# A change to a kernel

A Trainium2 kernel in raw Bass. Each change is traced through the code before it is run; then its result is given, and at the end why.

## The inputs

The reference program's inputs, by name, type and shape:

~~~text
x: float32 [2, 256, 256]
ctx_768: float32 [2, 4096, 192]
mask_BxS_bf1: bool [2, 256]
mask_BxS2_bf1: bool [2, 4096]
L0_xattn_Wq: float32 [256, 256]
L0_xattn_bq: float32 [256]
L0_xattn_Wk: float32 [192, 256]
L0_xattn_bk: float32 [256]
L0_xattn_Wv: float32 [192, 256]
L0_xattn_bv: float32 [256]
L0_xattn_Wo: float32 [256, 256]
L0_xattn_bo: float32 [256]
L0_attn_Uq: float32 [8, 32, 32]
L0_attn_Vq: float32 [8, 32, 32]
L0_attn_bq: float32 [8, 32]
L0_attn_Uk: float32 [8, 32, 32]
L0_attn_Vk: float32 [8, 32, 32]
L0_attn_bk: float32 [8, 32]
L0_attn_Uv: float32 [8, 32, 32]
L0_attn_Vv: float32 [8, 32, 32]
L0_attn_bv: float32 [8, 32]
L0_ffn_gate_w: float32 [16, 256]
L0_ffn_w1: float32 [16, 256, 128]
L0_ffn_w3: float32 [16, 256, 128]
L0_ffn_w2: float32 [16, 128, 256]
L1_xattn_Wq: float32 [256, 128]
L1_xattn_Wk: float32 [192, 128]
L1_xattn_Wv: float32 [192, 256]
L1_xattn_W_film_in: float32 [256, 512]
L1_xattn_b_film_in: float32 [512]
L1_xattn_W_film_out: float32 [256, 512]
L1_xattn_b_film_out: float32 [512]
L1_xattn_g_norm_in: float32 [256]
L1_xattn_b_norm_in: float32 [256]
L1_xattn_g_norm_out: float32 [256]
L1_xattn_b_norm_out: float32 [256]
L1_xattn_g_ffn: float32 [256]
L1_xattn_b_ffn: float32 [256]
L1_xattn_W1: float32 [256, 1024]
L1_xattn_b1: float32 [1024]
L1_xattn_W2: float32 [1024, 256]
L1_xattn_b2: float32 [256]
L1_xattn_log_dt: float32 [256]
L1_xattn_A_re: float32 [256, 64]
L1_xattn_A_im: float32 [256, 64]
L1_xattn_C_re: float32 [256, 64]
L1_xattn_C_im: float32 [256, 64]
L1_xattn_D_skip: float32 [256]
L1_xattn_mod_gate: float32 []
L1_attn_W_Q: float32 [8, 256, 32]
L1_attn_W_K: float32 [8, 256, 32]
L1_attn_W_V: float32 [8, 256, 32]
L1_attn_W_G: float32 [256, 256]
L1_attn_W_O: float32 [256, 256]
L1_attn_gn_weight: float32 [256]
L1_attn_gn_bias: float32 [256]
L1_ffn_W: float32 [32, 256, 256]
L1_ffn_b: float32 [32, 256]
L1_ffn_ids: int32 [8]
L1_ffn_weights: float32 [8]
~~~

## The kernel

This version passes the check below. Parts that the changes do not touch are left out, as marked.

~~~python
import math
import numpy as np
import concourse.bass as bass
from concourse import mybir
F32 = mybir.dt.float32
BF16 = mybir.dt.bfloat16
F32R = mybir.dt.float32r
I32 = mybir.dt.int32
U8 = mybir.dt.uint8
BYTES = {F32: 4, F32R: 4, BF16: 2, I32: 4, U8: 1}
ALU = mybir.AluOpType
ACT = mybir.ActivationFunctionType
# ... lines 13 to 17 left out
NB = 2
S = 256
T = NB * S
NT = T // P
S2 = 4096
H0, D0 = 16, 16
BLK = 512
NBB = S2 // BLK
NBLK = NB * NBB
NH = NB * H0
NCH = S2 // P
# ... lines 29 to 37 left out
    def up(self, ins, by=1):
        self.n += by
        return ins.then_inc(self.sem, by)
    def at(self, n):
        return self.sem, self.base + n
# ... lines 43 to 73 left out
def build(nc, ins, out):
    pe, act, dve, pool, sp = nc.tensor, nc.scalar, nc.vector, nc.gpsimd, nc.sync
# ... lines 76 to 83 left out
    def phase_begins(at=None):
# ... lines 85 to 108 left out
    bank = nc.alloc_psum_tensor("bank", [P, 8, 512], F32)
# ... lines 110 to 114 left out
    xn = sb("xn", [P, NT, D])
    xT = sb("xT", [P, 2, T])
# ... lines 117 to 133 left out
        ident_made.up(pool.affine_select(out=ident[:, :], in_=ident[:, :], compare_op=ALU.not_equal, fill=1.0,
                                         base=0, pattern=[[-1, P]], channel_multiplier=1))
# ... lines 136 to 161 left out
    def turn_scalar(k, banks=(0, 1)):
        for kt in range(2):
            act.wait_ge(*turned.at(2 * k + kt + 1))
            xT_made.up(act.copy(xT[:, kt, :], bank[:, banks[kt], :]))
# ... lines 166 to 179 left out
    NSTATE, LA, LB = 64, 32, 8
    W2S = 2 * NSTATE
    HALVINGS = 10
    LATER = END - 2 * S2 * 4 - 4 * 4 * DC * 4
    below = spot[0]
    spot[0] = LATER
    Bp = [sb(f"Bp{c}", [P, 4, LB, 32]) for c in "ri"]
    spot[0] = END - 2 * S2 * 4
    Ap = [sb(f"Ap{c}", [P, 4, LA, 32]) for c in "ri"]
# ... lines 189 to 239 left out
    def s4_scalar():
        for k, dst in enumerate(s4_dst):
# ... lines 242 to 244 left out
            s4T_made.up(act.copy(dst[:, :], bank[:, 7, k % 4 * P:(k % 4 + 1) * P]))
# ... lines 246 to 249 left out
    ks = [None, sb("ks1", [P, S2], F32R)]
    spot[0] = LATER + 2 * 4 * LB * 32 * 4
    qs = [sb(f"qs{j}", [P, S], F32R) for j in range(3)]
    nmax = sb("nmax", [P, 2, P], F32R)
    assert spot[0] <= END - 2 * S2 * 4
    spot[0] = END - S2 * 4
    kfirst = sb("kfirst", [P, S2], F32R)
# ... lines 257 to 285 left out
    k_parts_d = nc.dram_tensor("k_parts_d", [NB * D, 2, S2], F32).ap()
    k1_parts_d = nc.dram_tensor("k1_parts_d", [NB * P, 2, S2], F32).ap()
# ... lines 288 to 321 left out
        for name, at, n in WEIGHTS:
# ... lines 323 to 375 left out
    def keys_scalar():
# ... lines 377 to 381 left out
        def split_turned(n):
# ... lines 383 to 386 left out
            c_high.up(act.copy(ch[j][:, :], bank[:, 0, :]))
            c_high.up(act.copy(c2[j][0:DCM, :], bank[0:DCM, 1, :]))
        def copy_values(n, h):
# ... lines 390 to 393 left out
            v_copied.up(act.copy(V[:, c0:c0 + 2, :, 0:D0], bank[:, 5, :].rearrange("p (c h d) -> p c h d", c=2, h=H0)))
        def key_high(n, m):
# ... lines 396 to 400 left out
            else:
                kh_done.up(act.copy(kparts[n % 2][:, m, 0, :], bank[:, 2 + m, :]))
        act.wait_ge(*w_in_f.at(16 * 9))
        w_high.up(act.copy(w1h[:, :], wraw1[:, :]))
        w_high.up(act.copy(w2h[:, :], wraw2[:, :]))
        split_turned(0)
        act.wait_ge(*bias_in.at(32))
        for n in range(NBLK):
# ... lines 409 to 412 left out
            if n in (3, 4):
                act.wait_ge(*turned.at(n - 2))
                xT_made.up(act.copy(xT[:, n - 3, :], bank[:, 7, :]))
# ... lines 416 to 444 left out
    def keys_vector():
# ... lines 446 to 488 left out
        for n in range(NBLK):
# ... lines 490 to 504 left out
            if n == 1:
                norm_apply(xn, x)
# ... lines 507 to 512 left out
    def keys_tensor():
# ... lines 514 to 522 left out
        def turn_tokens(kt):
# ... lines 524 to 527 left out
            for i in range(NT):
                t = pe.transpose(bank[:, 7, i * P:(i + 1) * P], xn[:, i, kt * P:(kt + 1) * P], ident[:, :])
            turned.up(t)
        def queries(mt):
# ... lines 532 to 535 left out
            for kt in range(2):
                t = pe.matmul(bank[:, 7, :], wq[:, kt, mt * P:(mt + 1) * P], xT[:, kt, :], start=(kt == 0), stop=(kt == 1))
# ... lines 538 to 629 left out
    ks[0] = sb("ks0", [P, S2], F32R)
    s1, s2 = (sb(n, [P, 4, LA // 4, 32]) for n in ("s1", "s2"))
    assert spot[0] <= kparts_at + 2 * 3 * 2 * BLK * 4
    pT = sb("pT", [P, 8, 2 * S])
    sums = sb("sums", [P, NP_ - 1, P])
# ... lines 635 to 662 left out
    place = {what: at for at, what in enumerate(passing)}
    def powers_pool():
# ... lines 665 to 703 left out
        keep(Ap[0][:, :, 0, :], AR)
        keep(Ap[1][:, :, 0, :], AI)
        keep(Bp[0][:, :, 1, :], a[0][:, :])
        keep(Bp[1][:, :, 1, :], a[1][:, :])
        gps.then(pool.memset(Bp[0][:, :, 0, :], 1.0))
        gps.then(pool.memset(Bp[1][:, :, 0, :], 0.0))
# ... lines 710 to 714 left out
        def extend(pw, m, cur):
            zb = [q[:, :].rearrange("p (q a g) -> p q a g", q=4, a=1).to_broadcast([P, 4, min(m, LA // 4), 32]) for q in zz[cur]]
            for lo in range(0, m, LA // 4):
                n = min(m, LA // 4)
# ... lines 719 to 722 left out
        for m in (2, 4):
            cur = square(cur)
            extend(Bp, m, cur)
        for m in (1, 2, 4, 8, 16):
            cur = square(cur)
            extend(Ap, m, cur)
        powers_made.up(pool.tensor_scalar(Bp[1][:, :, :, :], Bp[1][:, :, :, :], -1.0, 0.0, ALU.mult, ALU.add))
# ... lines 730 to 737 left out
        at = place[p, "rows"]
# ... lines 739 to 750 left out
        at = place[p, "rows"]
# ... lines 752 to 781 left out
    def heads_tensor():
# ... lines 783 to 864 left out
        def project_batch(b):
# ... lines 866 to 869 left out
            for i in (2 * b, 2 * b + 1):
                for kt in range(2):
                    t = pe.matmul(bank[:, 3, i % 2 * D:(i % 2 + 1) * D], xT[:, kt, i * P:(i + 1) * P], wo[:, kt, :],
# ... lines 873 to 877 left out
        for p in range(NP_):
            for j in range(16):
                scores(p, j)
                for what in ahead(p, j):
                    if what[1] != "rows":
                        pass_on(*what)
                weigh_half(16 * p + j)
                for what in ahead(p, j):
                    if what[1] == "rows":
                        pass_on(*what)
# ... lines 888 to 901 left out
    def heads_scalar():
# ... lines 903 to 908 left out
        def sum_out(p):
# ... lines 910 to 912 left out
            oT_copied.up(act.copy(oT[:, :], bank[:, 7, :]))
# ... lines 914 to 921 left out
        xT_made.up(act.copy(xT[:, :, S:2 * S], bank[:, 1, :].rearrange("p (k n) -> p k n", k=2)))
    def heads_vector():
# ... lines 924 to 959 left out
        def add_batch(b):
            if b == 0:
                dve.wait_ge(*turned.at(3))
                xT_made.up(dve.tensor_copy(xT[:, :, 0:S], bank[:, 1, :].rearrange("p (k n) -> p k n", k=2)))
# ... lines 964 to 989 left out
    m8, mrow = sb("m8", [P, NB * S2 // P], U8), sb("mrow", [P, NB * S2 // P])
# ... lines 991 to 1004 left out
    mask_d = nc.dram_tensor("mask_d", [NB, S2], F32).ap()
# ... lines 1006 to 1012 left out
    def expert_high(e):
        j = e % WB
        act.wait_ge(*w_in[j].at(48 * (e // WB + 1)))
        wh_split.up(act.copy(w13p[j][:, 0, :, :, :], w13[j][:, :, :, :]))
        wh_split.up(act.copy(w2p[j][:, 0, :], w2e[j][:, :]))
# ... lines 1018 to 1082 left out
    def low_tensor():
        pe.wait_ge(*ln_made.at(4 * 2))
        turn_tensor(tokens_of(xn))
# ... lines 1086 to 1095 left out
        for m in range(2):
            pe.wait_ge(*xT_made.at(5 + m))
            for k in range(2):
                for h in range(4):
                    r = slice(h * DA, (h + 1) * DA)
                    t = pe.matmul(bank[r, 4 + 2 * m + k, :], lowW[r, k, m, :], xT[r, m, :], start=True, stop=True)
                low_up.up(t)
        for i in range(NT):
            for m in range(2):
                for h in range(4):
                    r, at = slice(h * DA, (h + 1) * DA), (2 * i + m) * DA
                    t = pe.matmul(bank[:, h, at:at + DA], xT[r, m, i * P:(i + 1) * P], lowW[r, 2, m, :],
# ... lines 1108 to 1196 left out
    def low_scalar():
# ... lines 1198 to 1200 left out
        lowW_copied.up(act.copy(lowW[:, :, :, :].rearrange("p c m d -> p (c m d)"), bank[:, 2, 0:6 * DA]))
# ... lines 1202 to 1211 left out
        vA_made.up(act.copy(vA[:, :, :, :].rearrange("p i (m h) d -> p h (i m) d", m=2),
                            bank[:, 0:4, 0:S].rearrange("p h (n d) -> p h n d", d=DA)))
        act.wait_ge(*wv_turned.at(1))
        wvT_made.up(act.copy(wvT[:, :, :].rearrange("p k c -> p (k c)"), bank[:, 5, 0:2 * DC]))
        wvT_made.up(act.copy(gwT[:, :, :].rearrange("p a b -> p (a b)"), bank[:, 5, 2 * DC:2 * DC + 2 * NE]))
        def copy_maxima(b, at):
            act.wait_ge(*mA_turned.at(b + 1))
            mT_made.up(act.copy(mT[:, b * S:(b + 1) * S], bank[:, at, 0:S]))
# ... lines 1220 to 1236 left out
        for k in range(2):
            act.wait_ge(*wvf_made.at(k + 1))
            wvf_copied.up(act.copy(wvf1[:, k, :], bank[:, 6 + k, :]))
    def low_vector():
        norm_stats(x)
        norm_apply(xn, x)
# ... lines 1243 to 1308 left out
    def moe_tensor():
        film_products(1, 4, (0,))
        pe.wait_ge(*ln_made.at(4 * 3))
        turn_tensor(tokens_of(xn))
        film_products(1, 4, (1,))
        pe.wait_ge(*xT_made.at(8))
        for i in range(NT):
            for kt in range(2):
                t = pe.matmul(bank[:, 7, i * NE:(i + 1) * NE], xT[:, kt, i * P:(i + 1) * P], gwT[:, kt, :],
                              start=(kt == 0), stop=(kt == 1))
        lg_made.up(t)
        def up(e):
            b0 = 2 * (e % 3)
            pe.wait_ge(*wh_split.at(2 * e + 1))
            pe.wait_ge(*wl_split.at(2 * e + 1))
            if e >= 3:
                pe.wait_ge(*hid_done.at(e - 2))
            for k in range(2):
                for n, (wp, xp) in enumerate(PRODUCTS):
                    for kt in range(2):
                        t = pe.matmul(bank[:, b0 + k, :], w13p[e % WB][:, wp, k, kt, :], xTp[:, xp, kt, :],
                                      start=(n == 0 and kt == 0), stop=(n == 2 and kt == 1))
            gu_made.up(t)
# ... lines 1332 to 1357 left out
    def moe_scalar():
        norm_scalar(2)
        def copy_film(k):
            act.wait_ge(*wvf_made.at(3 + k))
            wvf_copied.up(act.copy(wvf2[:, k, :], bank[0:DCM, 4 + k, :]))
        copy_film(0)
        for kt in range(2):
            act.wait_ge(*turned.at(2 * 3 + kt + 1))
            xT_made.up(act.copy(xT[:, kt, :], bank[:, kt, :]))
            xh_split.up(act.copy(xTp[:, 0, kt, :], bank[:, kt, :]))
# ... lines 1368 to 1376 left out
        def high(e):
# ... lines 1378 to 1380 left out
            hh_split.up(act.copy(hidp[e % 3][:, 0, :], hid[e % 2][:, :]))
# ... lines 1382 to 1389 left out
    def moe_vector():
        norm_vector(xn, x)
# ... lines 1392 to 1414 left out
        vec.then(dve.tensor_tensor(weight[:, :, :], prob[:, :, 0:NE], rest[:, :, 0:NE], ALU.subtract))
        for i in range(NT):
            vec.do(dve.tensor_scalar(weight[:, i, :], weight[:, i, :], den[:, i:i + 1], None, ALU.mult))
        vec.wait()
        def times_gate(e):
            dve.wait_ge(*gate_done.at(e + 1))
            if e >= 2:
                dve.wait_ge(*hh_split.at(e - 1))
            hid_done.up(dve.tensor_tensor(hid[e % 2][:, :], bank[:, 2 * (e % 3) + 1, :], gate[e % 2][:, :], ALU.mult))
        def low(e):
            dve.wait_ge(*hh_split.at(e + 1))
            hl_split.up(dve.tensor_tensor(hidp[e % 3][:, 1, :], hid[e % 2][:, :], hidp[e % 3][:, 0, :], ALU.subtract))
        def add(e):
            if e:
                dve.wait_ge(*y_added.at(NT * e))
            for i in range(NT):
                if i % 2 == 0:
                    dve.wait_ge(*y_made.at(2 * e + i // 2 + 1))
                y_added.up(dve.scalar_tensor_tensor(x[:, i, :], bank[:, 6 + i // 2, (i % 2) * D:(i % 2 + 1) * D],
                                                    weight[:, i, e:e + 1], x[:, i, :], ALU.mult, ALU.add))
        for e in range(2):
            times_gate(e)
            low(e)
        for e in range(NE):
            if e + 2 < NE:
                times_gate(e + 2)
            add(e)
            if e + 2 < NE:
                low(e + 2)
        dve.wait_ge(*y_added.at(NT * NE))
    run(moe_sync, moe_vector, moe_pool, moe_scalar, moe_tensor)
    phase_ends()
    phase_ends()
    H1, D1, KTOP = 4, 32, 32
    MASK_ROW = 3 * D1
    NROW1 = MASK_ROW + 1
    NTL, NGRP = NB * 2 * H1, NB * 2
    xkeep_d = nc.dram_tensor("xkeep_d", [2, P, NT, D], F32).ap()
    K_d = nc.dram_tensor("K_d", [S, D], F32).ap()
    film_in, tabs_in, vecs_in, ff_in, ff2_in, KT_in = (flag(n) for n in (
        "film_in", "tabs_in", "vecs_in", "ff_in", "ff2_in", "KT_in"))
    phase_begins()
    HID = 4 * D
    MT = HID // P
    NAMES = ("g_norm_out", "b_norm_out", "D_skip", "b2")
    K1s = [sb(f"K1s{h}", [P, S2], F32R) for h in range(H1)]
    ahead_top = spot[0]
    spot[0] = ahead_top - H1 * S2 * 4
    tabs = sb("tabs", [P, 4, 2, S])
    wvf1, wvf2 = sb("wvf1_", [P, 2, 2 * D]), sb("wvf2_", [DCM, 2, 2 * D])
    gb = sb("gb", [P, 2, 2 * D])
    vecs = sb("vecs", [P, len(NAMES), D])
    W1 = sb("W1", [P, 2, HID])
    xh = sb("xh", [P, NT, D])
    c0T = [sb("c0T1", [P, T]), sb("c0T2", [DCM, T])]
    W2 = sb("W2", [P, MT, D])
    xt = sb("xt", [P, NT, D])
    KT = sb("KT", [P, 2, D])
    mgate = sb("mgate", [P, 1])
    b1 = sb("b1", [P, MT])
    gcol = sb("gcol", [P, 2, 2])
    assert spot[0] <= ahead_top
    spot[0] = ahead_top
    qs1 = sb("qs1", [P, NB * H1, S], F32R)
    total = [sb("total0", [P, S2])]
    work = [sb(f"work{i}", [P, S2]) for i in range(3)]
    prepared = spot[0]
    spot[0] = prepared - S2 * 4
    xt_, xh_, norm_in = sb("xt_", [P, NT, D]), sb("xh_", [P, NT, D]), sb("norm_in", [P, 2, D])
    assert spot[0] <= prepared
    spot[0] = LATER + 2 * 4 * LB * 32 * 4
    wq1, wq3 = sb("wq1", [P, 2, P]), sb("wq3", [P, 2 * H1, 3, D1])
    assert spot[0] <= END - 2 * S2 * 4
    spot[0] = prepared
    k1_in = [[flag(f"k1_in{h}{k}") for k in range(4)] for h in range(H1)]
    wq1_in, norm_in_in, wq3_made, qone_made, q1_made, q1_high, q1_low, xh_made1, x_kept = (flag(n) for n in (
        "wq1_in", "norm_in_in", "wq3_made", "qone_made", "q1_made", "q1_high", "q1_low", "xh_made1", "x_kept"))
    def load_keys1(b, h, k):
        cols = slice(k * 1024, (k + 1) * 1024)
        r = slice(b * P + h * D1, b * P + (h + 1) * D1)
# ... lines 1495 to 1515 stand in the diff
            load_keys1(0, 0, k)
        for k, n in enumerate(("g_norm_in", "b_norm_in")):
            norm_in_in.up(sp.dma_start(norm_in[:, k, :], row("L1_xattn_" + n).to_broadcast([P, D])), 16)
        for h in range(1, H1):
            for k in range(4):
                load_keys1(0, h, k)
        sp.wait_ge(*xh_made1.at(2))
        for k, a in enumerate((xt_, xh_)):
            x_kept.up(sp.dma_start(xkeep_d[k], a[:, :, :]), 16)
    def prep_pool():
        qone_made.up(pool.memset(qs1[MASK_ROW:NROW1, :, :].bitcast(F32), 1.0))
        pool.wait_ge(*wq1_in.at(16))
        pool.wait_ge(*qone_made.at(1))
        wq3_made.up(pool.tensor_scalar(wq3[:, :, :, :], wq1[:, :, :].rearrange("p k (h a d) -> p (k h) a d", h=H1, a=1)
                                       .to_broadcast([P, 2 * H1, 3, D1]), 1.0, 0.0, ALU.mult, ALU.add))
        pool.wait_ge(*norm_in_in.at(32))
        pool.wait_ge(*wq3_made.at(1))
        pool.wait_ge(*ln_made.at(4 * 5))
        xh_made1.up(pool.tensor_tensor(xh_[:, :, :], xh_[:, :, :], norm_in[:, 0:1, :].to_broadcast([P, NT, D]), ALU.mult))
        pool.wait_ge(*xh_made1.at(1))
        xh_made1.up(pool.tensor_tensor(xh_[:, :, :], xh_[:, :, :], norm_in[:, 1:2, :].to_broadcast([P, NT, D]), ALU.add))
    def prep_tensor():
        pe.wait_ge(*ln_made.at(4 * 4))
        turn_tensor(tokens_of(xt_))
        pe.wait_ge(*wq3_made.at(1))
        pe.wait_ge(*xT_made.at(10))
    def query_product(h):
        for kt in range(2):
            t = pe.matmul(bank[0:MASK_ROW, 4 + h, :], wq3[:, kt * H1 + h, :, :].rearrange("p a d -> p (a d)"), xT[:, kt, :],
                          start=(kt == 0), stop=(kt == 1))
        q1_made.up(t)
    def query_high(h):
        act.wait_ge(*q1_made.at(h + 1))
        q1_high.up(act.activation(qs1[0:MASK_ROW, h:NB * H1:H1, :], bank[0:MASK_ROW, 4 + h, :].rearrange("p (b s) -> p b s", b=NB),
                                  ACT.Identity, scale=1.0 / math.sqrt(D1)))
    def query_low(h):
        low = slice(2 * D1, MASK_ROW)
        dve.wait_ge(*q1_high.at(h + 1))
        q1_low.up(dve.scalar_tensor_tensor(qs1[low, h:NB * H1:H1, :], bank[low, 4 + h, :].rearrange("p (b s) -> p b s", b=NB),
                                           1.0 / math.sqrt(D1), qs1[low, h:NB * H1:H1, :], ALU.mult, ALU.subtract))
    def prep_scalar():
        norm_scalar(3)
        turn_scalar(4)
        norm_scalar(4)
    def prep_vector():
        norm_vector(xt_, x)
# ... lines 1562 to 1569 stand in the diff
    LOW, FAR = -3e38, 1e30
    STEEP = 2.0 ** 66
    below = sb("below", [P, S2], BF16)
    minus = sb("minus", [P, P], BF16)
    cand = sb("cand", [P, NG, 8])
    cleft = sb("cleft", [P, NG * 8])
    top = [sb(f"top{j}", [P, KTOP]) for j in range(2)]
    count, steep = sb("count", [P, 1]), sb("steep", [P, 2])
    worst, over = sb("worst", [P, 1]), sb("over", [P, 1])
    over_i = [sb(f"over_i{j}", [1, 1], I32) for j in range(2)]
    ntop, steep_thr = sb("ntop", [P, 2]), sb("steep_thr", [P, 2])
    etop = sb("etop", [P, KTOP])
    ssum, lsum, ebias = (sb(n, [P, 2]) for n in ("ssum", "lsum", "ebias"))
    tm8 = sb("tm8", [P, NT], U8)
    tmask = sb("tmask", [P, NT])
    assert spot[0] <= LATER, spot[0] - LATER
    spot[0] = LATER
    cn = [sb(f"cn{j}", [P, 4, DC]) for j in range(NCN)]
    total += [sb(f"total{i}", [P, S2]) for i in (1, 2)]
    aT = [xT[:, j, :].rearrange("p (c q) -> p c q", c=4) for j in range(2)]
    c0 = xn[:, :, 0:DC]
    ctxn_d = ins["ctx_768"].rearrange("b (c p) d -> b p c d", p=P)
    flagged = dve.alloc_register("flagged")
    minus_made = flag("minus_made")
    cn_in = [flag(f"cn_in{j}") for j in range(NCN)]
    s_made, s_taken, sel, over_made, over_summed, over_in, exact, picked = (flag(n) for n in (
        "s_made", "s_taken", "sel", "over_made", "over_summed", "over_in", "exact", "picked"))
    lsum_made, ebias_made, added, below_made, steep_usual, e_summed = (flag(n) for n in (
        "lsum_made", "ebias_made", "added", "below_made", "steep_usual", "e_summed"))
    late_added = flag("late_added")
    total_turned, aT_made, c0_made, c0_copied, tm_in, tmask_made, c0_turned, c0T_made = (flag(n) for n in (
        "total_turned", "aT_made", "c0_made", "c0_copied", "tm_in", "tmask_made", "c0_turned", "c0T_made"))
    def home(t):
        return total[t // H1 % 3] if t % H1 == 0 else work[(3 * (t // H1) + t % H1 - 1) % 3]
    def nth_added(t):
        return 3 * (t // H1) + t % H1
    LAST = NTL - 1
    LATE = NTL - 2
    def pieces_of(s, k):
        return ([("cut", s - 2, k)] * (2 <= s <= NTL) + [("new", s + 1, k)] * (s + 1 < NTL)
                + [("cut", LAST, k - 1)] * (s == NTL and k > 0))
    order = [("new", 0, k) for k in range(4)]
    for s in range(NTL + 1):
        for k in range(4):
            order += pieces_of(s, k)
    order += [("cut", LAST, 3)]
    nth = {what: at for at, what in enumerate(order)}
    quads = {}
    for grp in range(NGRP - 1):
        first = 4 * grp + 6
        spots = [(first + j // 2, j % 2 * 2) for j in range(NQ)]
        if grp == NGRP - 2:
# ... lines 1622 to 1636 stand in the diff
            cn_in[at % NCN].up(sp.dma_start(cn[at % NCN][:, :, :],
                                            ctxn_d[at // (2 * NQ)][:, at % NQ * 4:at % NQ * 4 + 4, :]), 16)
        for at in range(NCN):
            load_context(at)
        def after_cut(t):
            sp.wait_ge(*s_made.at(nth["cut", t, 3] + 1))
        at = NCN
        for s in range(6, NTL + 1):
            if s < 6 + H1:
                for k in range(4):
                    sp.wait_ge(*s_made.at(nth["cut", s - 2, k] + 1))
                    load_keys1(1, s - 6, k)
            if s == NTL - 1:
                after_cut(LAST - 3)
                for k in range(4):
                    tabs_in.up(sp.dma_start(tabs[:, k, :, :], ins["dft"][k].rearrange("(t p) n -> p t n", p=P)), 16)
            if s == NTL:
                after_cut(LAST - 2)
                film_in.up(sp.dma_start(wvf1[:, :, :], wvf_d[0:P]), 16)
                film_in.up(sp.dma_start(wvf2[:, :, :], wvf_d[P:DC]), 16)
                for k, n in enumerate(("in", "out")):
                    film_in.up(sp.dma_start(gb[:, k, :], row("L1_xattn_b_film_" + n).to_broadcast([P, 2 * D])), 16)
                for k, n in enumerate(NAMES):
                    vecs_in.up(sp.dma_start(vecs[:, k, :], row("L1_xattn_" + n).to_broadcast([P, D])), 16)
            for k in range(4):
                if 4 * s + k in quads:
                    load_context(at)
                    at += 1
        after_cut(LAST - 1)
        sp.wait_ge(*x_kept.at(32))
        film_in.up(sp.dma_start(xh[:, :, :], xkeep_d[1]), 16)
        ff_in.up(sp.dma_start(W1[:, :, :], halves("L1_xattn_W1")), 16)
        after_cut(LAST)
        film_in.up(sp.dma_start(mgate[:, :], ins["L1_xattn_mod_gate"].rearrange("(a n) -> a n", a=1).to_broadcast([P, 1])), 16)
        sp.wait_ge(*K_stored.at(16 * 8))
        KT_in.up(sp.dma_start(KT[:, :, :], K_d.rearrange("(t p) d -> p t d", p=P)), 16)
        while at < NQ * NGRP:
            load_context(at)
            at += 1
        vecs_in.up(sp.dma_start(xt[:, :, :], xkeep_d[0]), 16)
        for k, n in enumerate(("g_ffn", "b_ffn")):
            ff_in.up(sp.dma_start(gcol[:, k, :], ins["L1_xattn_" + n].rearrange("(k p) -> p k", p=P)), 16)
        ff_in.up(sp.dma_start(b1[:, :], ins["L1_xattn_b1"].rearrange("(k p) -> p k", p=P)), 16)
        ff2_in.up(sp.dma_start(W2[:, :, :], halves("L1_xattn_W2")), 16)
    def best_tensor():
        def piece(what, t, k):
            b, qt, h = t // 8, t // H1 % 2, t % H1
            at = nth[what, t, k]
            q = slice(qt * P, (qt + 1) * P)
            b0 = 2 * (at % 3)
            if what == "new" and t < H1 and k == 0:
                pe.wait_ge(*q1_low.at(t + 1))
            if what == "new":
                pe.wait_ge(*k1_in[h][k].at(64 * (b + 1)))
            else:
                pe.wait_ge(*below_made.at(4 * t + k + 1))
            if at >= 3:
                pe.wait_ge(*s_taken.at(at - 2))
            for c in range(2):
                keys = slice((2 * k + c) * 512, (2 * k + c + 1) * 512)
                m = pe.matmul(bank[:, b0 + c, :], qs1[0:NROW1, b * H1 + h, q], K1s[h][0:NROW1, keys],
                              start=True, stop=(what == "new"))
                if what == "cut":
                    m = pe.matmul(bank[:, b0 + c, :], minus[:, :], below[:, keys], start=False, stop=True)
            s_made.up(m)
        def sum_over(t):
            pe.wait_ge(*over_made.at(t + 1))
            if t:
                pe.wait_ge(*over_in.at(t))
            pe.wait_ge(*aT_made.at(total_turned.n))
            over_summed.up(pe.matmul(bank[0:1, 6, 0:1], over[:, :], ones[:, 0:1], start=True, stop=True))
        def turn_quad(grp, n):
            at = NQ * grp + n
            if grp < NGRP - 1:
                pe.wait_ge(*added.at(4 * (3 * grp + 2) + n // 2 + 1))
            else:
                pe.wait_ge(*late_added.at(4 + n // 2 + 1))
            if at:
                pe.wait_ge(*aT_made.at(at))
            pe.wait_ge(*over_in.at(over_summed.n))
            for c in range(4):
                k0 = (4 * n + c) * P
                m = pe.transpose(bank[:, 6, c * P:(c + 1) * P], total[grp % 3][:, k0:k0 + P], ident[:, :])
            total_turned.up(m)
        def weigh_quad(grp, n):
            at = NQ * grp + n
            pe.wait_ge(*aT_made.at(at + 1))
            pe.wait_ge(*cn_in[at % NCN].at(16 * (at // NCN + 1)))
            if n == 0 and grp:
                pe.wait_ge(*c0_copied.at(grp))
            for c in range(4):
                m = pe.matmul(bank[:, 7, grp % 2 * 256:grp % 2 * 256 + DC], aT[at % 2][:, c, :], cn[at % NCN][:, c, :],
                              start=(n == 0 and c == 0), stop=(n == NQ - 1 and c == 3))
            c0_made.up(m)
        pe.wait_ge(*qone_made.at(1))
        query_product(0)
        query_product(1)
        piece("new", 0, 0)
        piece("new", 0, 1)
        query_product(2)
        pe.wait_ge(*q1_low.at(2))
        piece("new", 0, 2)
        piece("new", 0, 3)
        query_product(3)
# ... lines 1741 to 1758 stand in the diff
                turn_quad(*quads[g])
            if g + 1 in quads and g not in quads:
                turn_quad(*quads[g + 1])
        piece("cut", LAST, 3)
        for n in range(NQ):
            turn_quad(NGRP - 1, n)
            if n:
                weigh_quad(NGRP - 1, n - 1)
        weigh_quad(NGRP - 1, NQ - 1)
        for i in range(NT):
            pe.wait_ge(*c0_copied.at(i + 1))
            for k, (lo, n) in enumerate(((0, P), (P, DCM))):
                m = pe.transpose(bank[0:n, 4 + k, i * P:(i + 1) * P], c0[:, i, lo:lo + n], ident[:, :])
                if i == NT - 1:
                    c0_turned.up(m)
    def best_scalar():
        def copy_scores(t, k):
            at = nth["new", t, k]
            b0 = 2 * (at % 3)
            act.wait_ge(*s_made.at(at + 1))
            if t % H1 == 0 and t >= 3 * H1:
                act.wait_ge(*total_turned.at(NQ * (t // H1 - 2)))
            if t == 3:
                act.wait_ge(*x_kept.at(32))
            if t % H1 and nth_added(t) > 3:
                act.wait_ge(*added.at(4 * (nth_added(t) - 4) + k + 1))
            s_taken.up(act.copy(home(t)[:, k * 1024:(k + 1) * 1024], bank[:, b0:b0 + 2, :].rearrange("p c n -> p (c n)")))
        def sum_best(t):
            j = t % 2
            e_summed.up(act.activation(etop[:, :], top[j][:, :], ACT.Exp, bias=ntop[:, j:j + 1], accum_out=ssum[:, j:j + 1]))
        def log_sum(t):
            j = t % 2
            act.wait_ge(*e_summed.at(t + 1))
            lsum_made.up(act.activation(lsum[:, j:j + 1], ssum[:, j:j + 1], ACT.Ln, scale=float(H1)))
        def exp_bias(t):
            j = t % 2
            act.wait_ge(*lsum_made.at(t + 1))
            ebias_made.up(act.activation(ebias[:, j:j + 1], lsum[:, j:j + 1], ACT.Identity, bias=ntop[:, j:j + 1], scale=-1.0))
        def mark_below(t, k, n):
            act.wait_ge(*picked.at(t + 1))
            if t:
                act.wait_ge(*s_made.at(nth["cut", t - 1, k + n - 1] + 1))
            part = slice(k * 1024, (k + n) * 1024)
            below_made.up(act.activation(below[:, part], home(t)[:, part], ACT.Relu, bias=steep_thr[:, t % 2:t % 2 + 1],
                                         scale=steep[:, t % 2:t % 2 + 1]), n)
        def exps(t, k):
            at = nth["cut", t, k]
            b0 = 2 * (at % 3)
            if k == 0:
                act.wait_ge(*ebias_made.at(t + 1))
            act.wait_ge(*s_made.at(at + 1))
            s_taken.up(act.activation(home(t)[:, k * 1024:(k + 1) * 1024], bank[:, b0:b0 + 2, :].rearrange("p c n -> p (c n)"),
                                      ACT.Exp, bias=ebias[:, t % 2:t % 2 + 1]))
        def copy_quad(grp, n):
            at = NQ * grp + n
# ... lines 1814 to 1821 stand in the diff
        query_high(1)
        copy_scores(0, 0)
        copy_scores(0, 1)
        query_high(2)
        copy_scores(0, 2)
        copy_scores(0, 3)
# ... lines 1828 to 1842 stand in the diff
                    if k == 1:
                        sum_best(s - 1)
                    if k == 2:
                        log_sum(s - 1)
                    if k == 3:
                        exp_bias(s - 1)
                if s == NTL:
                    mark_below(s - 1, k, 1)
                    if k == 0:
# ... lines 1852 to 1859 stand in the diff
        for k, n in enumerate((P, DCM)):
            act.wait_ge(*c0_turned.at(k + 1))
            c0T_made.up(act.copy(c0T[k][:, :], bank[0:n, 4 + k, :]))
# ... lines 1863 to 1870 stand in the diff
            done.up(dve.max(dst, src))
            dve.wait_ge(*done.at(done.n))
            done.up(dve.match_replace(left, dst, src, LOW))
        def rounds(t):
            j = t % 2
            if t >= 2:
                dve.wait_ge(*ebias_made.at(t - 1))
            take8(top[j][:, 0:8], cand[:, :, :].rearrange("p g k -> p (g k)"), cleft[:, :], sel)
            for k in range(1, KTOP // 8 - 1):
                take8(top[j][:, 8 * k:8 * k + 8], cleft[:, :], cleft[:, :], sel)
            dve.wait_ge(*sel.at(sel.n))
            sel.up(dve.max(top[j][:, KTOP - 8:KTOP], cleft[:, :]))
            dve.tensor_reduce(worst[:, :], cand[:, :, 7], AX.X, ALU.max)
            dve.wait_ge(*sel.at(sel.n))
            sel.up(dve.tensor_scalar(cleft[:, :], cand[:, :, :].rearrange("p g k -> p (g k)"), top[j][:, KTOP - 1:KTOP], None,
                                     ALU.is_ge, ALU.add, accum_out=count[:, :]))
            dve.wait_ge(*sel.at(sel.n))
            over_made.up(dve.tensor_scalar(over[:, :], worst[:, :], top[j][:, KTOP - 1:KTOP], count[:, :], ALU.is_ge, ALU.add))
        def over_to_sbuf(t):
            dve.wait_ge(*over_summed.at(t + 1))
            over_in.up(dve.tensor_copy(over_i[t % 2][:, :], bank[0:1, 6, 0:1]))
        def settle(t):
            j = t % 2
            dve.wait_ge(*over_in.at(t + 1))
            dve.wait_ge(*steep_usual.at(max(t + 1, 2)))
            dve.reg_load(flagged, over_i[j][0:1, 0:1])
            with dve.If_ne(flagged, P * KTOP):
                exact.up(dve.match_replace(home(t)[:, :], top[j][:, 0:8], home(t)[:, :], LOW))
                for k in range(1, KTOP // 8):
                    take8(top[j][:, 8 * k:8 * k + 8], home(t)[:, :], home(t)[:, :], exact)
                exact.up(dve.memset(steep[:, j:j + 1], 1.0))
                exact.up(dve.memset(steep_thr[:, j:j + 1], FAR))
            with dve.If_eq(flagged, P * KTOP):
                dve.tensor_scalar(steep_thr[:, j:j + 1], top[j][:, KTOP - 1:KTOP], STEEP, None, ALU.mult).then_inc(exact.sem, NEX)
            dve.wait_ge(*exact.at(NEX * (t + 1)))
            picked.up(dve.tensor_scalar(ntop[:, j:j + 1], top[j][:, 0:1], -1.0, None, ALU.mult))
        def add_late(t, k):
            part = slice(k * 1024, (k + 1) * 1024)
            dve.wait_ge(*s_taken.at(nth["cut", t, k] + 1))
            if t == LATE:
                dve.wait_ge(*added.at(4 * nth_added(t - 1) - 3 + k))
            else:
                dve.wait_ge(*late_added.at(k + 1))
            late_added.up(dve.tensor_tensor(total[(NGRP - 1) % 3][:, part], total[(NGRP - 1) % 3][:, part], home(t)[:, part], ALU.add))
        def copy_c0(grp):
            dve.wait_ge(*c0_made.at(NQ * (grp + 1)))
            if grp == 0:
                dve.wait_ge(*tmask_made.at(1))
                dve.wait_ge(*K_stored.at(16 * 8))
            c0_copied.up(dve.tensor_scalar(c0[:, grp, :], bank[:, 7, grp % 2 * 256:grp % 2 * 256 + DC], tmask[:, grp:grp + 1],
                                           None, ALU.mult))
        query_low(0)
        query_low(1)
        for s in range(NTL + 1):
            for k in range(4):
                if s < NTL:
                    candidates(s, k)
                if s == 0 and k % 2:
                    query_low(2 + k // 2)
                if k == (s < NTL) and 1 <= s <= NTL:
                    over_to_sbuf(s - 1)
                    settle(s - 1)
            if s < NTL:
                rounds(s)
            if s == 1:
                dve.wait_ge(*tm_in.at(16))
                tmask_made.up(dve.tensor_copy(tmask[:, :], tm8[:, :]))
            if s >= 9 and (s - 9) % H1 == 0:
                copy_c0((s - 9) // H1)
        for t in (LATE, LAST):
            for k in range(4):
                add_late(t, k)
                if (t, k) == (LAST, 0):
                    copy_c0(NGRP - 2)
        copy_c0(NGRP - 1)
    def best_pool():
        for j in range(2):
            steep_usual.up(pool.memset(steep[:, j:j + 1], -STEEP))
        for t in range(LATE):
            pool.wait_ge(*below_made.at(4 * (t + 1)))
            steep_usual.up(pool.memset(steep[:, t % 2:t % 2 + 1], -STEEP))
            if t % H1 == 0:
                continue
            acc = total[t // H1 % 3]
            for k in range(4):
# ... lines 1956 to 1959 left out
                added.up(pool.tensor_tensor(acc[:, part], acc[:, part], home(t)[:, part], ALU.add))
# ... lines 1961 to 2032 left out
    def film_tensor():
# ... lines 2034 to 2079 left out
        def up(m):
            if m >= 2:
                pe.wait_ge(*ffh_made.at(m - 1))
            for kt in range(2):
                t = pe.matmul(bank[:, 2 + m % 2, :], W1g[:, kt, m * P:(m + 1) * P], xT[:, kt, :], start=(kt == 0), stop=(kt == 1))
            ff_up.up(t)
# ... lines 2086 to 2094 left out
    def film_scalar():
        for c in range(2):
            act.wait_ge(*Kf_made.at(c + 1))
            Kf_copied.up(act.copy(Kf[:, c, :, :].rearrange("p f d -> p (f d)"), bank[:, c, :]))
# ... lines 2099 to 2213 left out
    def ret_tensor():
# ... lines 2215 to 2219 left out
        turn_tensor(tokens_of(xn))
        pe.wait_ge(*xT_made.at(14))
        pe.wait_ge(*wmT_made.at(2))
        for k, (c, m) in enumerate(ROTATED):
            for kt in range(2):
                t = pe.matmul(bank[:, 2 + k, :], wr_[c][:, kt, m * P:(m + 1) * P], xT[:, kt, :], start=(kt == 0), stop=(kt == 1))
            rot_made.up(t)
        def project_pair(c, b, done):
            for i in (2 * b, 2 * b + 1):
                for kt in range(2):
                    t = pe.matmul(bank[:, 6 + b, i % 2 * D:(i % 2 + 1) * D], xT[:, kt, i * P:(i + 1) * P], wr_[c][:, kt, :],
# ... lines 2231 to 2267 left out
        def project_batch(w, b, done):
            for i in (2 * b, 2 * b + 1):
                for kt in range(2):
                    t = pe.matmul(bank[:, 4 + i, 0:D], xT[:, kt, i * P:(i + 1) * P], w[:, kt, :], start=(kt == 0), stop=(kt == 1))
# ... lines 2272 to 2295 left out
        for b in range(NB):
            pe.wait_ge(*n_made.at(2 * b + 2))
            turn_batch(tokens_of(xn), b, 2 + b, xn_turned)
            pe.wait_ge(*xnT_made.at(b + 1))
            project_batch(wmT, b, a_made)
    def ret_scalar():
        for kt in range(2):
            act.wait_ge(*mix_turned.at(kt + 1))
            wmT_made.up(act.copy(wmT[:, kt, :], bank[:, 4 + kt, 0:D]))
# ... lines 2305 to 2307 left out
        for b in range(NB):
            act.wait_ge(*v_made.at(b + 1))
            v_copied.up(act.copy(vr[:, 2 * b:2 * b + 2, :].rearrange("p t d -> p (t d)"), bank[:, 6 + b, :]))
# ... lines 2311 to 2313 left out
        def copy_turned(n):
# ... lines 2315 to 2317 left out
            yT_copied.up(act.copy(yT[n % 2][:, :], bank[:, 4 + n % 2, 0:S]))
# ... lines 2319 to 2324 left out
        def copy_batch(b, from_bank, turned_, done):
            act.wait_ge(*turned_.at(b + 1))
            done.up(act.copy(xT[:, :, b * S:(b + 1) * S], bank[:, from_bank, :].rearrange("p (k n) -> p k n", k=2)))
# ... lines 2328 to 2344 left out
    def ret_vector():
        norm_vector(xn, x)
# ... lines 2347 to 2382 left out
        for b in range(NB):
# ... lines 2384 to 2397 left out
            for i in tiles:
                vec.do(dve.tensor_scalar(xn[:, i, :], x[:, i, :], mv[:, i, 0:1], rstd[:, i:i + 1], ALU.subtract, ALU.mult), n_made)
# ... lines 2400 to 2428 left out
~~~

## The check

Each version is built for the chip and then run in the instruction-level simulator with its race detector on. The run must end, and the outputs must be finite and agree with the reference within bounds. A version can fail by a data race, a semaphore race, a deadlock, NaN or inf, wrong values, a read of memory that it has not written, or a refusal by the build. The simulator fills memory that was never written with NaN and refuses most reads of bytes that still belong to an earlier tile.

## Change 1, to the kernel above

~~~diff
--- before.py
+++ after.py
@@ -1495,21 +1495,22 @@
         for s, part in enumerate((0, 1, 0)):
             k1_in[h][k].up(sp.dma_start(K1s[h][s * D1:(s + 1) * D1, cols].bitcast(F32), k1_parts_d[r, part, cols]), 16)
         k1_in[h][k].up(sp.dma_start(K1s[h][MASK_ROW:NROW1, cols].bitcast(F32), mask_d[b:b + 1, cols]), 16)
-    kst = [a.rearrange("p i d -> p (i d)").rearrange("p (a g) -> p a g", a=LA) for a in (xn[:, :, :], xT[:, :, :])]
+    kst = xn[:, 0:2, :].rearrange("p i d -> p (i d)").rearrange("p (t b g) -> p t b g", t=2, b=LB)
     K_made, K_copied, K_stored = flag("K_made"), flag("K_copied"), flag("K_stored")
     def kernel_sixteenth(at, k_bank):
         for i in range(4 * at, 4 * at + 4):
             hs, g = slice(i // 32 * NSTATE, (i // 32 + 1) * NSTATE), i % 32
             for c in range(2):
                 for q in range(4):
-                    m = pe.matmul(bank[32 * q:32 * q + LB, k_bank, i % 16 * LA:(i % 16 + 1) * LA],
-                                  Bp[c][hs, q, :, g], Ap[c][hs, q, :, g], start=(c == 0), stop=(c == 1))
-        if at % 4 == 3:
+                    m = pe.matmul(bank[32 * q:32 * q + LA, k_bank, i * LB:(i + 1) * LB],
+                                  Ap[c][hs, q, :, g], Bp[c][hs, q, :, g], start=(c == 0), stop=(c == 1))
+        if at % 8 == 7:
             K_made.up(m)
-    def copy_kernel(n, k_bank):
-        act.wait_ge(*K_made.at(n + 1))
-        K_copied.up(act.copy(kst[n // 2][:, :, n % 2 * 16:n % 2 * 16 + 16].rearrange("p a g -> p g a"),
-                             bank[:, k_bank, :].rearrange("p (g a) -> p g a", a=LA)))
+    def copy_kernel(k_bank):
+        act.wait_ge(*K_made.at(2))
+        for t in range(2):
+            K_copied.up(act.copy(kst[:, t, :, :].rearrange("p b g -> p g b"),
+                                 bank[:, k_bank, 256 * t:256 * (t + 1)].rearrange("p (g b) -> p g b", b=LB)))
     def prep_sync():
         wq1_in.up(sp.dma_start(wq1[:, :, :], halves("L1_xattn_Wq")), 16)
         for k in range(4):
@@ -1562,8 +1563,8 @@
         vec.wait()
         norm_vector(xh_, xt_)
     run(prep_sync, prep_pool, prep_vector, prep_scalar, prep_tensor)
-    GC = 128
-    NG = S2 // GC
+    NG, NGQ = 40, 10
+    edge = [g // NGQ * 1024 + g % NGQ * 1024 // NGQ for g in range(NG)] + [S2]
     NQ = 8
     NEX = 9
     NCN = 4
@@ -1622,15 +1623,16 @@
             spots = [(first, 0), (first, 2)] + [(first + 1, k) for k in range(4)] + [(first + 2, k) for k in range(2)]
         for n, (s, k) in enumerate(spots):
             quads[4 * s + k] = (grp, n)
-    K_BANK, K_TURN = 7, 5
+    K_BANK, MINUS_TURN, K_LAST = 7, 5, 11
+    sixteenths = (1, 1, 1, 1, 2, 2, 2, 2, 1, 1, 1, 1)
     def best_sync():
         tm_in.up(sp.dma_start(tm8[:, :], ins["mask_BxS_bf1"].rearrange("b (t p) -> p (b t)", p=P)), 16)
         for t in range(2):
-            sp.wait_ge(*K_copied.at(2 * t + 2))
+            sp.wait_ge(*K_copied.at(t + 1))
             for q in range(4):
                 at = t * P + q * 32
-                K_stored.up(sp.dma_start(K_d.rearrange("(a b) d -> b a d", b=LB)[:, :, at:at + 32],
-                                         kst[t][32 * q:32 * q + LB, :, :]), 16)
+                K_stored.up(sp.dma_start(K_d.rearrange("(a b) d -> a b d", b=LB)[:, :, at:at + 32],
+                                         kst[32 * q:32 * q + LA, t, :, :]), 16)
         def load_context(at):
             if at >= NCN:
                 sp.wait_ge(*c0_made.at(at - NCN + 1))
@@ -1741,18 +1743,27 @@
         pe.wait_ge(*powers_made.at(1))
         for g in range(4 * (NTL + 1)):
             s, k = g // 4, g % 4
+            if g == 2 * 4:
+                pe.wait_ge(*minus_made.at(1))
+            if g == K_LAST + 1:
+                pe.wait_ge(*K_copied.at(2))
+            sums_now = s > 0 and k == (s < NTL)
             for what in pieces_of(s, k):
+                if sums_now and what[0] == "new":
+                    if s == 1:
+                        pe.wait_ge(*q1_low.at(H1))
+                    sum_over(s - 1)
+                    sums_now = False
                 piece(*what)
-            if s and k == (s < NTL):
-                if s == 1:
+            if sums_now:
+                sum_over(s - 1)
+            if g <= K_LAST:
+                if g == 0:
                     pe.wait_ge(*q1_low.at(H1))
-                sum_over(s - 1)
-            if g == K_TURN:
-                for n in range(16):
-                    if n and n % 4 == 0:
-                        pe.wait_ge(*K_copied.at(n // 4))
+                for n in range(sum(sixteenths[:g]), sum(sixteenths[:g + 1])):
+                    if n == 8:
+                        pe.wait_ge(*K_made.at(1))
                     kernel_sixteenth(n, K_BANK)
-                pe.wait_ge(*minus_made.at(1))
             if g - 1 in quads:
                 weigh_quad(*quads[g - 1])
             if g in quads and g - 1 in quads:
@@ -1814,8 +1825,6 @@
             act.wait_ge(*total_turned.at(at + 1))
             if at >= 2:
                 act.wait_ge(*c0_made.at(at - 1))
-            else:
-                act.wait_ge(*K_stored.at(16 * 8))
             aT_made.up(act.copy(xT[:, at % 2, :], bank[:, 6, :]))
         act.preload_act_table_set("natural_log_exp_and_others")
         query_high(0)
@@ -1828,15 +1837,17 @@
         query_high(3)
         for s in range(NTL + 1):
             for k in range(4):
+                if 4 * s + k in quads:
+                    copy_quad(*quads[4 * s + k])
                 for what, t, piece in pieces_of(s, k):
                     if what == "new":
                         copy_scores(t, piece)
                     else:
                         exps(t, piece)
-                if 4 * s + k == K_TURN:
+                if 4 * s + k == MINUS_TURN:
                     minus_made.up(act.activation(minus[:, :], identb[:, :], ACT.Identity, scale=-1.0))
-                    for quarter in range(4):
-                        copy_kernel(quarter, K_BANK)
+                if 4 * s + k == K_LAST:
+                    copy_kernel(K_BANK)
                 if 1 <= s < NTL:
                     if k % 2:
                         mark_below(s - 1, k - 1, 2)
@@ -1852,8 +1863,6 @@
                         sum_best(s - 1)
                         log_sum(s - 1)
                         exp_bias(s - 1)
-                if 4 * s + k in quads:
-                    copy_quad(*quads[4 * s + k])
         exps(LAST, 3)
         for n in range(NQ):
             copy_quad(NGRP - 1, n)
@@ -1863,8 +1872,8 @@
     def best_vector():
         def candidates(t, k):
             dve.wait_ge(*s_taken.at(nth["new", t, k] + 1))
-            for g in range(8 * k, 8 * k + 8):
-                m = dve.max(cand[:, g, :], home(t)[:, g * GC:(g + 1) * GC])
+            for g in range(NGQ * k, NGQ * (k + 1)):
+                m = dve.max(cand[:, g, :], home(t)[:, edge[g]:edge[g + 1]])
             sel.up(m)
         def take8(dst, src, left, done):
             dve.wait_ge(*done.at(done.n))
~~~

### Trace

1. The diff, hunk by hunk.
- Hunk 1: `kst` becomes a view of `xn[:, 0:2, :]`, shape [P, 2, 8, 32]. `kernel_sixteenth` swaps operands (`Ap` stationary, `Bp` moving), output `bank[32q:32q+32, 7, i*8:(i+1)*8]`; `K_made` rises at `at % 8 == 7`. `copy_kernel` makes two copies after `K_made.at(2)`.
- Hunk 2: `NG` 32 to 40, `edge` list; `cand`, `cleft` grow.
- Hunk 3: new constants, `sixteenths`; `best_sync` waits on `K_copied.at(t + 1)`, new `K_d` view.
- Hunk 4: `best_tensor` spreads the sixteenths over g = 0..11, moves `sum_over` before the "new" piece, moves the `minus_made` and `K_copied` waits.
- Hunk 5: `copy_quad` loses the `K_stored` wait.
- Hunks 6, 7: `copy_quad` moves to the top of each step; `minus` at g = 5, `copy_kernel` at g = 11.
- Hunk 8: `candidates` uses `edge`.

2. Shapes. `sixteenths` sums to 4 + 8 + 4 = 16, so n = 0..15 and i = 0..63. Columns `i*8` span 0..511, one bank. `Ap[c][hs, q, :, g]` is [64, 32] and `Bp` [64, 8], so the output is [32, 8] at partition 32q, matching the slice. With D = 256, `xn[:, 0:2, :]` has 512 elements = 2·8·32.

3. Values. i = 0..31 (first `hs` half) fills columns 0..255 and i = 32..63 fills 256..511; the copy maps columns `256*t` to `kst[:, t]`. In the old code, quarters n = 0, 1 (i < 32) went to `kst[0]`, so t still equals the `hs` half. `K_d` row `a*8 + b`, column `t*128 + q*32 + g` comes from partition 32q + a, element (t, b, g). The DMA shapes are [32, 8, 32] on both sides and the product is symmetric in the swap.

4. Accumulation. Each i issues c = 0 with `start` on the four quadrants, then c = 1. The Trainium skill's page PSUM — Partial Sum Buffer states that a first matmul clears bits, not data, over bank × written quadrants. Finished columns of earlier i keep their data. Interleaved matmuls go to banks 0..5 (`b0 = 2 * (at % 3)`) and 6, so no bank 7 group is interrupted.

5. Row tiles in bank 7. i < 32 uses partitions 0..63, i ≥ 32 uses 64..127, a different row tile into one bank. n = 8 is the first with i = 32. `if n == 8: pe.wait_ge(*K_made.at(1))` waits for the increment on the last matmul of n = 7. The same page states that matmuls complete in program order, so all first-half writes are done. By cumulative sums, g = 5 covers n = 6, 7 and g = 6 covers n = 8, 9: the increment precedes the wait.

6. Does bank 7 still hold query 3 at g = 0? `query_product(3)` writes bank 7; `query_high(3)` and `query_low(3)` read it. `if g == 0: pe.wait_ge(*q1_low.at(H1))` comes before n = 0, and `query_low` itself waits on `q1_high.at(h + 1)`. Both readers are covered. Can value 4 be reached? `query_low(3)` runs at s = 0, k = 3 after `candidates(0, 3)`, needing `s_taken` 4. ACT gives that in `copy_scores(0, 3)`, followed by `query_high(3)`; both need only PE work issued before the loop. No cycle arises.

7. Later use of bank 7. `copy_kernel` reads after `K_made.at(2)` (n = 15, g = 11). PE waits for `K_copied.at(2)` at g = 12; the first `weigh_quad` comes after g = 24. Before `copy_kernel`, ACT at g = 11 needs only PE pieces of g ≤ 11. Its `mark_below(1, 0, 2)` at g = 9 waits for cut (0, 1), issued at g = 9. PE's cut (0, 3) needs `below_made` 4, given at ACT g = 7. The handover is free of a cycle.

8. `kst` in `xn`. `c0 = xn[:, :, 0:DC]` is overwritten by `copy_c0(0)`, which holds `dve.wait_ge(*K_stored.at(16 * 8))`; eight DMAs give 128. Later groups follow on the same queue behind that wait. `kst` no longer touches `xT`, so the `K_stored` wait dropped from `copy_quad` guarded nothing that remains. SP waits for `K_copied` 1 then 2, both from ACT in queue order. The context loads behind them are needed only from g = 25. The old code already wrote `xn` in this phase from ACT at an earlier point, behind the same `phase` boundary, and no printed reader of `xn` stands in prep.

9. `minus`. The first cut is at s = 2, g = 8, and `if g == 2 * 4: pe.wait_ge(*minus_made.at(1))` stands before its pieces. ACT writes it at g = 5, with no dependence on later PE work.

10. `sum_over(s - 1)` moved before new (s+1, 1). It waits on `over_made.at(s)` from `rounds(s - 1)`, which needs new (s-1, ·), long issued, and `ebias_made.at(s - 2)`, given at ACT step (s-2, 3). `over_in.at(s - 1)` comes from DVE step s - 1. It also waits on `aT_made.at(total_turned.n)`: quads turned by PE up to g - 1, copied by ACT at step g at the latest. Example: grp 2 has quads at g = 60..63; PE turns `quads[61]` at the end of g = 60. At g = 61 = (15, 1) there is no new piece (s + 1 = 16), so the fallback runs. At g = 65 there is none. For (14, 1), g = 57: the last turn is `quads[58]`, turned at g = 57's end, so the count covers only `quads[56]`. For grp 0, spots are k = 0, 2: quad at g = 26 is turned at the end of g = 25, after `sum_over`. With `copy_quad` now first in ACT's step, the copy precedes `copy_scores` of that step in any case, so no cycle forms.

11. `copy_quad` first. It waits on `total_turned.at(at + 1)` and `c0_made.at(at - 1)`. For isolated quads the turn happens at PE g - 1. For consecutive quads (g = 61, 62, ...), `if g in quads and g - 1 in quads: turn_quad` runs at the end of PE step g, which corrects step 10's example: `quads[61]` is turned at the end of g = 61. ACT at g = 61 then waits for it before `exps(13, 1)`. PE g = 61 issues cut (13, 1), needing `s_taken.at(at - 2)`, three pieces back, and `below_made` from ACT s = 14; then `sum_over(14)` needs `rounds(14)` and the copy of `quads[60]`, all earlier. `turn_quad` needs `over_in` 15 from DVE after `candidates(15, 1)`, copied at ACT s = 14, and `added` for grp 2 (t = 11), long done. At g = 64 = (16, 0), `sum_over(15)` needs `rounds(15)`, `ebias_made` 14 from ACT (14, 3), and the copy at ACT g = 63; cut (14, 0) needs `below_made` 57 from ACT g = 61. At g = 65, cut (15, 0) needs `mark_below(15, 0, 1)` from ACT g = 64, which follows `copy_quad(quads[64])`, turned at PE g = 64. Each chain points backwards.

12. `edge`: 0, 102, 204, ..., 921, 1024; widths 102 or 103, each quarter ends on a multiple of 1024, so `candidates(t, k)` reads only the piece it waited for. Coverage is complete, and the exact fallback is unchanged. `cand` and `cleft` grow by 256 bytes each; the total under `assert spot[0] <= LATER` cannot be formed from the printed lines.

13. Weighing. No fault follows from the printed lines. The riskiest new access is the second row tile writing bank 7, closed by `pe.wait_ge(*K_made.at(1))` at n = 8; next is the early write at g = 0, closed by `q1_low.at(H1)`. The space assert stays unsummed. The forecast is a pass.

Verdict before the run: it passes the check (chance of passing: 77 in 100).

### Result

The version passed the check.

## Why change 1 passed

A near version failed with a data race:

~~~text
PsumBankConflict: PSUM bank conflict (core 0): PE WRITE(bank) and the earlier PE WRITE(bank) both use PSUM bank 7, partitions 0-31, and nothing orders them: the earlier instruction is PE instruction #4349 and engine PE is only synchronized with PE instructions through #4187. PSUM collision: two Tensor Engine matmuls from different row tiles (stationary operands at SBUF partitions 0 and 64, tiling mode 64x32) write the same PSUM bank quadrant (partitions 0-31 and 0-31) without ordering. The PE array runs different row tiles of one tiling mode concurrently; on trn2 this is NRT error 1004 (PSUM_COLLISION) at 4 or more fp32 columns per matmul and silently wrong sums at 1-2 columns.
[cut]
~~~

From that version to this one:

~~~diff
--- before.py
+++ after.py
@@ -1505,8 +1505,8 @@
                     m = pe.matmul(bank[32 * q:32 * q + LA, k_bank, i * LB:(i + 1) * LB],
                                   Ap[c][hs, q, :, g], Bp[c][hs, q, :, g], start=(c == 0), stop=(c == 1))
-        if at == 15:
+        if at % 8 == 7:
             K_made.up(m)
     def copy_kernel(k_bank):
-        act.wait_ge(*K_made.at(1))
+        act.wait_ge(*K_made.at(2))
         for t in range(2):
             K_copied.up(act.copy(kst[:, t, :, :].rearrange("p b g -> p g b"),
@@ -1762,4 +1762,6 @@
                     pe.wait_ge(*q1_low.at(H1))
                 for n in range(sum(sixteenths[:g]), sum(sixteenths[:g + 1])):
+                    if n == 8:
+                        pe.wait_ge(*K_made.at(1))
                     kernel_sixteenth(n, K_BANK)
             if g - 1 in quads:
~~~

The change swaps the matmul operands and packs all 64 products into bank 7 in one fill. `hs` follows `i // 32`, so the stationary `Ap[c][hs, q, :, g]` starts at partition 0 for i = 0..31 and at partition 64 for i = 32..63. These are two row tiles writing the same quadrants of one bank, `bank[32 * q:32 * q + LA, k_bank, ...]`.

The deciding rule comes from the message and from the Trainium skill's page PSUM — Partial Sum Buffer, which agree: different row tiles of one tiling mode may not write the same bank quadrant at once, and software must synchronize them. Disjoint columns do not help.

The near version raised `K_made` only at `at == 15` and had no wait between the halves that covers all of the first half. Its message names bank 7, partitions 0-31, and stationary operands at partitions 0 and 64; the pair is likely a q = 0 matmul of each half.

This version raises `K_made` at `at % 8 == 7`, so value 1 comes on completion of the last matmul of n = 7 (i = 31). `if n == 8: pe.wait_ge(*K_made.at(1))` holds i = 32 until then, and `copy_kernel` accordingly waits for 2. In the earlier kernel the switch at n = 8 stood behind `pe.wait_ge(*K_copied.at(n // 4))`, which this change removed.

On a chip. No chip run of this version is shown, and a pass in the simulator leaves that open.

The trace in hindsight. Step 5 decided it: it found the row-tile switch at n = 8 and the wait on `K_made.at(1)`. Step 10 is false in "PE turns `quads[61]` at the end of g = 60": the turn comes at the end of g = 61, as step 11 corrected. Its range "60..63" is partial: grp 2 has quads at g = 56, 58, 60, 61, 62, 63, 64, 65. Its statement that `quads[58]` is turned at the end of g = 57, after `sum_over`, holds. Step 8 rested on the left-out `phase_ends` and `norm_vector` bodies. The pass settles the `assert spot[0] <= LATER` left unsummed in step 12.

To carry over. When a change packs matmuls into one PSUM bank or removes a PE wait between them, list the start partition of each stationary operand. Where it changes while bank, quadrant and tiling mode stay the same, look for a PE wait that implies the completion of the last matmul of the earlier row tile, or an explicit drain.
